# A change to a kernel

A Trainium2 kernel in Tile for eight cores. Each change is traced through the code before it is run; then its result is given, and at the end why.

## The inputs

From the reference program:

~~~python
kernel_name = 'mk_seq_preln_d1_jaxref_r8_865fb7'
~~~

The reference program's inputs, by name, type and shape, before any split over the cores:

~~~text
L0_attn_hidden_states: bfloat16 [8, 256, 256]
L0_attn_wq: bfloat16 [2048, 256]
L0_attn_wk: bfloat16 [512, 256]
L0_attn_wv: bfloat16 [512, 256]
L0_attn_wo: bfloat16 [256, 2048]
L0_attn_wq_s: bfloat16 [2048, 256]
L0_attn_wk_s: bfloat16 [512, 256]
L0_attn_wv_s: bfloat16 [512, 256]
L0_attn_wo_s: bfloat16 [256, 2048]
L0_ffn_gate_kernel: bfloat16 [256, 8]
L0_ffn_w0_kernel: bfloat16 [8, 256, 512]
L0_ffn_w1_kernel: bfloat16 [8, 256, 512]
L0_ffn_wo_kernel: bfloat16 [8, 512, 256]
~~~

## The kernel

This version passes the check below.

~~~python
import numpy as np
import ml_dtypes
from concourse import bass, mybir
from concourse.libnrt import PhysicalAddress, get_dma_mask_from_physical, logical_to_physical_core_id
F32 = mybir.dt.float32
BF = mybir.dt.bfloat16
AF = mybir.ActivationFunctionType
ALU = mybir.AluOpType
MESH = ("core_a", "core_b", "hbm")
SLOTS = 64
def input_shard_spec():
    return {"L0_attn_hidden_states": (MESH, None, None)}
def _consts():
    inv = 1.0 / 500000.0 ** (np.arange(0, 64, 2, dtype=np.float64) / 64)
    ang = np.arange(256, dtype=np.float64)[None, :] * inv[:, None]
    cos = np.tile(np.cos(ang), (4, 1))
    sin = np.tile(np.sin(ang), (4, 1))
    mask = np.where(np.arange(128)[:, None] > np.arange(128)[None, :], -1e30, 0.0)
    tri = np.triu(np.ones((128, 128)))
    slot = np.tile(np.arange(1, SLOTS + 1, dtype=np.float64), (128, 1))
    return np.concatenate([cos, cos, -sin, sin, np.eye(128), mask, mask, mask, mask, tri, slot], axis=1).astype(ml_dtypes.bfloat16)
def _address(arm, rank):
    logical = arm.logical - arm.logical % 8 + rank
    return PhysicalAddress.from_phys(logical_to_physical_core_id(logical, arm.node_id_4) % 128, node_id=arm.node_id_4)
def kernel(tc, ins, outs):
    nc = tc.nc
    x_d = ins["L0_attn_hidden_states"]
    out_d = outs[0]
    cst_d = nc.inline_tensor(_consts(), name="rope_ident")
    groups = [list(range(8))]
    from contextlib import ExitStack
    with ExitStack() as ctx:
        cp = ctx.enter_context(tc.sbuf_pool(name="cp", bufs=1))
        wp = ctx.enter_context(tc.sbuf_pool(name="wp", bufs=1))
        sm = ctx.enter_context(tc.sbuf_pool(name="sm", bufs=2))
        x_sb = cp.tile([128, 2, 256], BF, name="x_sb")
        nc.sync.dma_start(out=x_sb[:], in_=x_d[0].rearrange("(q p) c -> p q c", p=128))
        idt = cp.tile([128, 640], BF, name="idt")
        nc.scalar.dma_start(out=idt[:], in_=cst_d[:, 1024:1664])
        ident = idt[:, 0:128]
        cst = cp.tile([128, 1024], BF, name="cst")
        coscos = cst[:, 0:512].rearrange("p (a b) -> p a b", a=2)
        sinsin = cst[:, 512:1024].rearrange("p (a b) -> p a b", a=2)
        nc.scalar.preload_act_table(AF.Exp)
        wk_n = wp.tile([128, 4, 256], BF, name="wk_n")
        wq_n = [wp.tile([128, 4, 256], BF, name=f"wq_n{b}") for b in range(2)]
        wq_v = ins["L0_attn_wq"][:, :].rearrange("(n b p) c -> n p b c", p=128, n=4)
        nc.scalar.dma_start(out=wk_n[:], in_=ins["L0_attn_wk"][:, :].rearrange("(b p) c -> p b c", p=128))
        for b in range(2):
            nc.scalar.dma_start(out=wq_n[b][:], in_=wq_v[b])
        nc.scalar.dma_start(out=cst[:], in_=cst_d[:, 0:1024])
        wq_p = wp.tile([128, 2048], BF, name="wq_p")
        wq_g = ins["L0_attn_wq"][1024:2048, :].rearrange("(i jh d) c -> i d jh c", i=4, d=32)
        for i in range(4):
            nc.sync.dma_start(out=wq_p[32 * i:32 * i + 32, :].rearrange("p (a c) -> p a c", c=256), in_=wq_g[i])
        wqT = wp.tile([128, 2, 1024], BF, name="wqT")
        wqT1 = wp.tile([128, 16, 128], BF, name="wqT1")
        wvT = wp.tile([128, 2, 512], BF, name="wvT")
        woT = wp.tile([128, 16, 256], BF, name="woT")
        nc.sync.dma_start_transpose(out=wvT[:], in_=ins["L0_attn_wv"][:, :])
        nc.sync.dma_start_transpose(out=wqT1[:], in_=wq_p[:])
        nc.sync.dma_start_transpose(out=woT[:], in_=ins["L0_attn_wo"][:, :])
        gk = cp.tile([128, 2, 8], BF, name="gk")
        nc.sync.dma_start(out=gk[:], in_=ins["L0_ffn_gate_kernel"][:, :].rearrange("(k p) e -> p k e", p=128))
        dsp = cp.tile([128, 128 + SLOTS], BF, name="dsp")
        nc.sync.dma_start(out=dsp[:], in_=cst_d[:, 1664:1792 + SLOTS])
        w0, w1, wo = [], [], []
        for e in range(8):
            for lst, nm, k in ((w0, "w0", 2), (w1, "w1", 2), (wo, "wo", 4)):
                t = wp.tile([128, k, 1024 // k], BF, name=f"{nm}_{e}")
                nc.sync.dma_start(out=t[:], in_=ins[f"L0_ffn_{nm}_kernel"][e].rearrange("(k p) m -> p k m", p=128))
                lst.append(t)
        nhalf = cp.tile([128, 1], F32, name="nhalf")
        nc.gpsimd.memset(nhalf[:], -0.5)
        v_sb = cp.tile([128, 2, 8, 65], BF, name="v_sb")
        nc.gpsimd.memset(v_sb[:, :, :, 64:65], 1.0)
        def stats(src, q):
            st = sm.tile([128, 6], F32, name="st", tag="st", bufs=4)
            mv = sm.tile([128, 2], F32, name="mv", tag="mv", bufs=4)
            rs = sm.tile([128, 1], F32, name="rs", tag="rs", bufs=4)
            nc.vector.bn_stats(out=st[:], in_=src[:, q, :])
            nc.vector.bn_aggr(out=mv[:], in_=st[:])
            nc.vector.tensor_scalar(out=rs[:], in0=mv[:, 1:2], scalar1=1e-5, scalar2=None, op0=ALU.add)
            nc.gpsimd.tensor_tensor(out=rs[:], in0=rs[:], in1=nhalf[:], op=ALU.pow)
            return mv, rs
        def scale(dst, src, q, mv, rs):
            return nc.vector.tensor_scalar(out=dst[:, q, :], in0=src[:, q, :], scalar1=mv[:, 0:1], scalar2=rs[:, 0:1],
                                           op0=ALU.subtract, op1=ALU.mult)
        xn = cp.tile([128, 2, 256], BF, name="xn")
        for q in range(2):
            xn_ins = scale(xn, x_sb, q, *stats(x_sb, q))
        xnT = cp.tile([128, 2, 256], BF, name="xnT")
        wkT = wp.tile([128, 2, 1024 // 2], BF, name="wkT")
        kR = cp.tile([128, 2, 2, 256], BF, name="kR")
        qR = cp.tile([128, 8, 2, 256], BF, name="qR")
        o_sb = cp.tile([128, 2, 2048], BF, name="o_sb")
        oT = cp.tile([128, 2, 16, 128], BF, name="oT")
        x1 = cp.tile([128, 2, 256], F32, name="x1")
        rl_all = cp.tile([128, 16, 4, 1], F32, name="rl_all")
        ones = cp.tile([128, 1], BF, name="ones")
        nc.vector.memset(ones[:], 1.0)
        with tc.psum_pool(name="psA", bufs=2, reuse_waits="tile") as ps, tc.manual_schedule(engines={mybir.EngineType.PE, mybir.EngineType.Pool}):
            turn = [0]
            def mtile(dt, shape):
                if turn[0] is not None:
                    turn[0] += 1
                    if turn[0] % 4 == 0:
                        return ps.tile(shape, dt, name="ma", tag="acc", bufs=1)
                return ps.tile(shape, dt, name="m", tag="m", bufs=3)
            def w_transpose(src):
                m = mtile(BF, [128, 2, 512])
                for cc in range(2):
                    for b in range(4):
                        nc.tensor.transpose(m[:, cc, b * 128:(b + 1) * 128], src[:, b, cc * 128:(cc + 1) * 128], ident)
                return m
            def x_transpose():
                m = mtile(BF, [128, 2, 256])
                for q in range(2):
                    for cc in range(2):
                        nc.tensor.transpose(m[:, cc, q * 128:(q + 1) * 128], xn[:, q, cc * 128:(cc + 1) * 128], ident)
                nc.vector.tensor_copy(out=xnT[:], in_=m[:])
            rope_n = [0]
            def rope(m, dst):
                raw = sm.tile([128, 2, 256], BF, name="raw", tag="raw", bufs=4)
                t1 = sm.tile([128, 2, 256], BF, name="t1", tag="t1", bufs=4)
                t2 = sm.tile([128, 2, 256], BF, name="t2", tag="t2", bufs=4)
                nc.scalar.copy(out=raw[:], in_=m[:])
                nc.vector.tensor_tensor(out=t1[:], in0=raw[:], in1=coscos, op=ALU.mult)
                nc.vector.tensor_tensor(out=t2[:], in0=raw[:, ::-1, :], in1=sinsin, op=ALU.mult)
                rope_n[0] += 1
                eng = nc.gpsimd if 4 <= rope_n[0] <= 8 else nc.vector
                eng.tensor_tensor(out=dst, in0=t1[:], in1=t2[:], op=ALU.add)
            def proj(stat):
                m = mtile(F32, [128, 2, 256])
                for h in range(2):
                    for cc in range(2):
                        nc.tensor.matmul(m[:, h, :], lhsT=stat(h, cc), rhs=xnT[:, cc, :],
                                         start=cc == 0, stop=cc == 1)
                return m
            def wk_block():
                m = w_transpose(wk_n)
                for cc in range(2):
                    for G in range(2):
                        nc.scalar.copy(
                            out=wkT[:, cc, G * 256:(G + 1) * 256].rearrange("p (h i d) -> p i h d", h=2, i=4),
                            in_=m[:, cc, G * 256:(G + 1) * 256].rearrange("p (i h d) -> p i h d", i=4, h=2))
            def wq_block(b):
                m = w_transpose(wq_n[b])
                for cc in range(2):
                    dst = wqT[:, cc, :].rearrange("p (jh i d) -> p i jh d", jh=8, i=4)[:, 2 * b:2 * b + 2]
                    src = m[:, cc, :].rearrange("p (i jh d) -> p i jh d", i=2, jh=8)
                    if cc == 0:
                        nc.scalar.copy(out=dst, in_=src)
                    else:
                        nc.vector.tensor_copy(out=dst, in_=src)
            def q_tile(t):
                def stat(h, cc):
                    if t < 4:
                        c0 = t * 256 + h * 128
                        return wqT[:, cc, c0:c0 + 128]
                    return wqT1[:, (t - 4) * 4 + h * 2 + cc, :]
                rope(proj(stat), qR[:, t])
            def k_tile(G):
                rope(proj(lambda h, cc: wkT[:, cc, G * 256 + h * 128:G * 256 + h * 128 + 128]), kR[:, G])
            def v_proj(kt):
                m = mtile(F32, [128, 512])
                for cc in range(2):
                    nc.tensor.matmul(m[:], lhsT=xnT[:, cc, kt * 128:(kt + 1) * 128], rhs=wvT[:, cc, :],
                                     start=cc == 0, stop=cc == 1)
                nc.scalar.copy(out=v_sb[:, kt, :, 0:64], in_=m[:].rearrange("p (g d) -> p g d", g=8))
            def scores(u):
                G, cols = u
                n = len(cols) * 128
                P = sm.tile([128, 4, 512], BF, name="P", tag="P", bufs=3)
                sp = [ps.tile([128, 2, 512], F32, name="s", tag="s", bufs=2) for _ in range(2)]
                c = 0
                while c < len(cols):
                    t, qt, kt = cols[c]
                    w = 2 if cols[c + 1:c + 2] == [(t, qt + 1, kt)] else 1
                    for h in range(2):
                        for i in range(4):
                            r = slice(32 * i, 32 * i + 32)
                            nc.tensor.matmul(sp[i // 2][:, i % 2, c * 128:(c + w) * 128],
                                             lhsT=kR[r, G, h, kt * 128:(kt + 1) * 128],
                                             rhs=qR[r, t, h, qt * 128:(qt + w) * 128],
                                             start=h == 0 and c == 0, stop=False)
                    c += w
                diag = [c for c, (t, qt, kt) in enumerate(cols) if qt == kt]
                runs = [(0, 4)] if len(diag) == 4 else [(c, 1) for c in diag]
                for i in range(4):
                    for c, w in runs:
                        nc.tensor.matmul(sp[i // 2][:, i % 2, c * 128:(c + w) * 128], lhsT=ident,
                                         rhs=idt[:, 128:128 + w * 128], start=False, stop=c == runs[-1][0])
                for pr in range(2):
                    last_exp[0] = nc.scalar.activation(out=P[:, 2 * pr:2 * pr + 2, 0:n], in_=sp[pr][:, :, 0:n],
                                                       func=AF.Exp, scale=0.125)
                return u, P
            def attend(uP):
                (G, cols), P = uP
                for t, qt in sorted({(t, qt) for t, qt, kt in cols}):
                    o = mtile(F32, [128, 4, 65])
                    for i in range(4):
                        for kt in range(qt + 1):
                            c = cols.index((t, qt, kt)) * 128
                            nc.tensor.matmul(o[:, i, :], lhsT=P[:, i, c:c + 128], rhs=v_sb[:, kt, 4 * G + i, :],
                                             start=kt == 0, stop=kt == qt)
                    rl = rl_all[:, t * 2 + qt]
                    nc.vector.reciprocal(out=rl, in_=o[:, :, 64:65])
                    nc.vector.tensor_tensor(out=o_sb[:, qt, :].rearrange("p (g j d) -> p j g d", g=8, j=4)[:, t % 4, 4 * G:4 * G + 4, :],
                                            in0=o[:, :, 0:64], in1=rl.broadcast_to([128, 4, 64]), op=ALU.mult)
            def chunks(G, jp):
                return [(4 * G + i) * 2 + jp for i in range(4)]
            def o_transpose(G, pairs, dve=False):
                m = mtile(BF, [128, 8, 128])
                for x, (jp, qt) in enumerate(pairs):
                    for k, n in enumerate(chunks(G, jp)):
                        nc.tensor.transpose(m[:, x * 4 + k, :], o_sb[:, qt, n * 128:(n + 1) * 128], ident)
                for x, (jp, qt) in enumerate(pairs):
                    dst = oT[:, qt].rearrange("p (g jp) k -> p jp g k", jp=2)[:, jp, 4 * G:4 * G + 4, :]
                    (nc.scalar.copy if x and not dve else nc.vector.tensor_copy)(out=dst, in_=m[:, x * 4:x * 4 + 4])
            def out_proj(qt, between=None):
                m = mtile(F32, [128, 256])
                for n in range(16):
                    if n == 8 and between:
                        between()
                    nc.tensor.matmul(m[:], lhsT=oT[:, qt, n, :], rhs=woT[:, n, :], start=n == 0, stop=n == 15)
                nc.vector.tensor_tensor(out=x1[:, qt, :], in0=m[:], in1=x_sb[:, qt, :], op=ALU.add)
            def pre_moe(q):
                mv, rs = stats(x1, q)
                nc.vector.tensor_scalar(out=xf[:, q, :], in0=x1[:, q, :], scalar1=mv[:, 0:1], scalar2=None, op0=ALU.subtract)
                nc.vector.tensor_scalar(out=xh[:, q, :], in0=xf[:, q, :], scalar1=rs[:, 0:1], scalar2=None, op0=ALU.mult)
                nc.vector.scalar_tensor_tensor(out=xl[:, q, :], in0=xf[:, q, :], scalar=rs[:, 0:1], in1=xh[:, q, :],
                                               op0=ALU.mult, op1=ALU.subtract)
            def x_tr(q, lo=False):
                src, dst = (xl, xlT) if lo else (xh, xhT)
                m = mtile(BF, [128, 2, 128])
                for cc in range(2):
                    nc.tensor.transpose(m[:, cc, :], src[:, q, cc * 128:(cc + 1) * 128], ident)
                (nc.scalar.copy if lo else nc.vector.tensor_copy)(out=dst[:, q], in_=m[:])
            def gate(q, gather=True):
                m = mtile(F32, [128, 8])
                for n in range(4):
                    nc.tensor.matmul(m[:], lhsT=(xhT, xlT)[n // 2][:, q, n % 2, :], rhs=gk[:, n % 2, :], start=n == 0, stop=n == 3)
                lg = sm.tile([128, 8], F32, name="lg")
                top = sm.tile([128, 8], F32, name="top")
                nc.vector.max(out=top[:], in_=m[:])
                if gather:
                    nc.vector.tensor_scalar(out=sel[:, q, :], in0=m[:], scalar1=top[:, 1:2], scalar2=None, op0=ALU.is_ge)
                nc.vector.tensor_copy(out=lg[:], in_=m[:])
                return lg, top
            def weights(q, lg, top):
                th = sm.tile([128, 2], F32, name="th")
                c1 = sm.tile([128, 8], F32, name="c1")
                nc.vector.tensor_tensor(out=th[:, 0:1], in0=top[:, 0:1], in1=top[:, 1:2], op=ALU.subtract)
                nc.scalar.activation(out=th[:, 0:1], in_=th[:, 0:1], func=AF.Tanh, scale=0.5)
                nc.vector.tensor_scalar(out=th[:, 1:2], in0=th[:, 0:1], scalar1=-0.5, scalar2=0.5, op0=ALU.mult, op1=ALU.add)
                nc.vector.tensor_scalar(out=c1[:], in0=lg[:], scalar1=top[:, 0:1], scalar2=th[:, 0:1],
                                        op0=ALU.is_equal, op1=ALU.mult)
                nc.vector.tensor_scalar(out=comb[:, q, :], in0=lg[:], scalar1=top[:, 1:2], scalar2=th[:, 1:2],
                                        op0=ALU.is_ge, op1=ALU.mult)
                nc.vector.tensor_tensor(out=comb[:, q, :], in0=comb[:, q, :], in1=c1[:], op=ALU.add)
            def pairs(v, q):
                v = v.rearrange("p (a b) -> p a b", b=2)
                return v[:, :, ::-1] if q else v
            def place(q):
                m = mtile(F32, [128, 8])
                nc.tensor.matmul(m[:], lhsT=dsp[:, 0:128], rhs=sel[:, q, :], start=True, stop=True)
                nc.vector.tensor_tensor(out=pos[:, q, :], in0=m[:], in1=sel[:, q, :], op=ALU.mult)
                nc.vector.tensor_tensor(
                    out=Pm[:, q].rearrange("p (a b) k -> p a b k", b=2),
                    in0=dsp[:, 128:128 + SLOTS].unsqueeze(1).unsqueeze(1).broadcast_to([128, 4, 2, SLOTS]),
                    in1=pairs(pos[:, q, :], q).unsqueeze(3).broadcast_to([128, 4, 2, SLOTS]), op=ALU.is_equal)
            def gather(q):
                for cc in range(2):
                    m = mtile(F32, [128, 4, 2, SLOTS])
                    nc.tensor.matmul(m[:].rearrange("p a b k -> p (a b k)"), lhsT=xh[:, q, cc * 128:(cc + 1) * 128],
                                     rhs=Pm[:, q].rearrange("p e k -> p (e k)"), start=True, stop=True)
                    dst = xg[:, cc].rearrange("p (a b) s k -> p a (b s) k", b=2)
                    dst = dst[:, :, 2:0:-1, :] if q else dst[:, :, 0::3, :]
                    for a in range(0, 4, 2 if q else 4):
                        b = a + 2 if q else 4
                        (nc.vector.tensor_copy if cc else nc.scalar.copy)(out=dst[:, a:b], in_=m[:, a:b])
            def unplace(q):
                nc.gpsimd.tensor_tensor(
                    out=Wm[:, q].rearrange("p (a b) k -> p a b k", b=2),
                    in0=Pm[:, q].rearrange("p (a b) k -> p a b k", b=2),
                    in1=pairs(comb[:, q, :], q).unsqueeze(3).broadcast_to([128, 4, 2, SLOTS]), op=ALU.mult)
                m = mtile(BF, [128, 4, 128])
                for a in range(4):
                    nc.tensor.transpose(m[:, a, :], Wm[:, q, 2 * a:2 * a + 2, :].rearrange("p b k -> p (b k)"), ident)
                for b in range(2):
                    r = slice(b * 64, b * 64 + 64)
                    nc.vector.tensor_copy(out=WT[r, q].rearrange("p (a b) t -> p a b t", b=2)[:, :, b ^ q, :], in_=m[r])
            def up(q, e):
                return q, e, act(up_cols(htile(), e, lambda cc: xhT[:, q, cc, :], 0, 128))
            def htile():
                return ps.tile([128, 2, 512], F32, name="h", tag="s", bufs=2)
            def up_cols(h, e, rhs, c0, c1):
                for n, w_ in enumerate((w0, w1)):
                    for mc in range(4):
                        for cc in range(2):
                            nc.tensor.matmul(h[:, n, mc * 128 + c0:mc * 128 + c1], lhsT=w_[e][:, cc, mc * 128:(mc + 1) * 128],
                                             rhs=rhs(cc), start=cc == 0, stop=cc == 1)
                return h
            def slots(e, s0, s1):
                return lambda cc: xg[:, cc, e, s0:s1].rearrange("p s k -> p (s k)")
            def act(h):
                sl = sm.tile([128, 512], BF, name="sl", tag="sl", bufs=3)
                it = sm.tile([128, 4, 128], BF, name="it", tag="it", bufs=3)
                nc.scalar.activation(out=sl[:], in_=h[:, 0, :], func=AF.Silu)
                nc.vector.tensor_tensor(out=it[:].rearrange("p a b -> p (a b)"), in0=h[:, 1, :], in1=sl[:], op=ALU.mult)
                return it
            def up_half(e, q):
                b = (e & 1) ^ q
                h = early[e] if e in early else early.setdefault(e, htile())
                up_cols(h, e, slots(e, b, b + 1), b * 64, b * 64 + 64)
            def up_g(e):
                if e in early:
                    up_half(e, 1)
                    return e, act(early[e])
                return e, act(up_cols(htile(), e, slots(e, 0, 2), 0, 128))
            def down_g(e, it):
                y = mtile(F32, [128, 256])
                for k in range(4):
                    nc.tensor.matmul(y[:], lhsT=it[:, k, :], rhs=wo[e][:, k, :], start=k == 0, stop=k == 3)
                ys = sm.tile([128, 256], BF, name="ys", tag="ys", bufs=3)
                nc.scalar.copy(out=ys[:], in_=y[:])
                return e, ys
            def spread(acc, e, ys):
                for q in range(2):
                    nc.tensor.matmul(acc[:, q, :], lhsT=WT[:, q, e, :], rhs=ys[:], start=e == 0 and q == 0,
                                     stop=e == 7 and q == 1)
            def down(q, e, it):
                y = mtile(F32, [128, 256])
                for k in range(4):
                    nc.tensor.matmul(y[:], lhsT=it[:, k, :], rhs=wo[e][:, k, :], start=k == 0, stop=k == 3)
                nc.vector.scalar_tensor_tensor(out=(ob if e == 7 else x2)[:, q, :], in0=y[:], scalar=comb[:, q, e:e + 1],
                                               in1=(x2 if e else x1)[:, q, :], op0=ALU.mult, op1=ALU.add)
            def checks():
                lim = sm.tile([128, 3], F32, name="lim")
                bad = sm.tile([128, 4], BF, name="bad")
                cnt = cp.tile([1, 2], mybir.dt.int32, name="cnt")
                flat = rl_all[:].rearrange("p a b c -> p (a b c)")
                nc.vector.tensor_reduce(out=lim[:, 0:1], in_=flat, axis=mybir.AxisListType.X, op=ALU.min)
                nc.vector.tensor_reduce(out=lim[:, 1:2], in_=flat, axis=mybir.AxisListType.X, op=ALU.max)
                nc.vector.tensor_scalar(out=bad[:, 0:1], in0=lim[:, 0:1], scalar1=1e-30, scalar2=None, op0=ALU.is_lt)
                nc.vector.tensor_scalar(out=bad[:, 1:2], in0=lim[:, 1:2], scalar1=1e30, scalar2=None, op0=ALU.is_gt)
                nc.vector.tensor_reduce(out=lim[:, 2:3], in_=pos[:], axis=mybir.AxisListType.XY, op=ALU.max)
                nc.vector.tensor_scalar(out=bad[:, 2:3], in0=lim[:, 2:3], scalar1=float(SLOTS), scalar2=None, op0=ALU.is_gt)
                nc.vector.tensor_tensor(out=bad[:, 0:1], in0=bad[:, 0:1], in1=bad[:, 1:2], op=ALU.add)
                nc.vector.tensor_tensor(out=bad[:, 1:2], in0=bad[:, 0:1], in1=bad[:, 2:3], op=ALU.add)
                m = mtile(F32, [1, 2])
                nc.tensor.matmul(m[:], lhsT=ones[:], rhs=bad[:, 0:2], start=True, stop=True)
                nc.vector.tensor_copy(out=cnt[:], in_=m[:])
                return cnt
            def safe_attention():
                for t in range(8):
                    G = t // 4
                    for i in range(4):
                        r = slice(32 * i, 32 * i + 32)
                        c0 = ((4 * G + i) * 4 + t % 4) * 64
                        for qt in range(2):
                            nk = (qt + 1) * 128
                            S = mtile(F32, [128, 256])
                            for h in range(2):
                                nc.tensor.matmul(S[:, 0:nk], lhsT=qR[r, t, h, qt * 128:(qt + 1) * 128], rhs=kR[r, G, h, 0:nk],
                                                 start=h == 0, stop=False)
                            nc.tensor.matmul(S[:, qt * 128:nk], lhsT=idt[:, 128:256], rhs=ident, start=False, stop=True)
                            mx = sm.tile([128, 2], F32, name="mx")
                            nc.vector.tensor_reduce(out=mx[:, 0:1], in_=S[:, 0:nk], axis=mybir.AxisListType.X, op=ALU.max)
                            nc.vector.tensor_scalar(out=mx[:, 1:2], in0=mx[:, 0:1], scalar1=-0.125, scalar2=None, op0=ALU.mult)
                            Ps = sm.tile([128, 2, 128], BF, name="Ps")
                            nc.scalar.activation(out=Ps[:, 0:qt + 1, :].rearrange("p a b -> p (a b)"), in_=S[:, 0:nk], func=AF.Exp,
                                                 bias=mx[:, 1:2], scale=0.125)
                            pm = mtile(BF, [128, 2, 128])
                            pT = sm.tile([128, 2, 128], BF, name="pT")
                            for kt in range(qt + 1):
                                nc.tensor.transpose(pm[:, kt, :], Ps[:, kt, :], ident)
                            nc.vector.tensor_copy(out=pT[:, 0:qt + 1, :], in_=pm[:, 0:qt + 1, :])
                            o = mtile(F32, [128, 65])
                            for kt in range(qt + 1):
                                nc.tensor.matmul(o[:], lhsT=pT[:, kt, :], rhs=v_sb[:, kt, 4 * G + i, :], start=kt == 0, stop=kt == qt)
                            nc.vector.reciprocal(out=mx[:, 0:1], in_=o[:, 64:65])
                            nc.vector.tensor_scalar(out=o_sb[:, qt, c0:c0 + 64], in0=o[:, 0:64], scalar1=mx[:, 0:1], scalar2=None,
                                                    op0=ALU.mult)
                for qt in range(2):
                    for G in range(2):
                        o_transpose(G, [(0, qt), (1, qt)])
                    out_proj(qt)
                    pre_moe(qt)
                    x_tr(qt)
                    x_tr(qt, True)
                    weights(qt, *gate(qt, False))
            def dense_moe():
                for qt in range(2):
                    for e in range(8):
                        down(*up(qt, e))
            last_exp = [None]
            U = [(0, [(t, 0, 0), (t, 1, 0), (t, 1, 1)]) for t in range(4)]
            U.append((1, [(t, 0, 0) for t in range(4, 8)]))
            U += [(1, [(t, 1, kt) for t in (a, a + 1) for kt in range(2)]) for a in (4, 6)]
            xh = cp.tile([128, 2, 256], BF, name="xh")
            xf = cp.tile([128, 2, 256], F32, name="xf")
            xl = cp.tile([128, 2, 256], BF, name="xl")
            xhT = cp.tile([128, 2, 2, 128], BF, name="xhT")
            xlT = cp.tile([128, 2, 2, 128], BF, name="xlT")
            comb = cp.tile([128, 2, 8], F32, name="comb")
            x2 = cp.tile([128, 2, 256], F32, name="x2")
            sel = cp.tile([128, 2, 8], BF, name="sel")
            pos = cp.tile([128, 2, 8], BF, name="pos")
            Pm = cp.tile([128, 2, 8, SLOTS], BF, name="Pm")
            Wm = cp.tile([128, 2, 8, SLOTS], BF, name="Wm")
            xg = cp.tile([128, 2, 8, 2, SLOTS], BF, name="xg")
            WT = cp.tile([128, 2, 8, 128], BF, name="WT")
            nc.gpsimd.memset(WT[:], 0.0)
            ob = cp.tile([128, 2, 256], BF, name="ob")
            every = [cp.tile([128, 7, 256], BF, name=f"every{q}") for q in range(2)]
            junk = cp.tile([128, 512], BF, name="junk")
            nc.vector.memset(junk[:], 0.0)
            jp = ps.tile([128, 2, 512], F32, name="jp", tag="s", bufs=2)
            for n in range(9):
                nc.tensor.matmul(jp[:, n % 2, :], lhsT=junk[:, 0:128], rhs=junk[:], start=True, stop=True)
            with tc.issue_after(xn_ins.ins):
                wk_block()
            x_transpose()
            wq_block(0)
            wq_block(1)
            k_tile(0)
            q_tile(0)
            q_tile(1)
            v_proj(0)
            v_proj(1)
            q_tile(2)
            p0 = scores(U[0])
            q_tile(3)
            p1 = scores(U[1])
            attend(p0)
            k_tile(1)
            q_tile(4)
            p2 = scores(U[2])
            attend(p1)
            q_tile(5)
            q_tile(6)
            q_tile(7)
            p3 = scores(U[3])
            attend(p2)
            o_transpose(0, [(0, 0), (0, 1)])
            p4 = scores(U[4])
            attend(p3)
            p5 = scores(U[5])
            o_transpose(0, [(1, 0), (1, 1)])
            attend(p4)
            p6 = scores(U[6])
            o_transpose(1, [(0, 0), (1, 0)], True)
            attend(p5)
            with tc.issue_after(last_exp[0].ins):
                nc.scalar.preload_act_table(AF.Silu)
                attend(p6)
                out_proj(0, lambda: o_transpose(1, [(0, 1), (1, 1)]))
                pre_moe(0)
                with tc.high_priority():
                    out_proj(1)
                    pre_moe(1)
                x_tr(0)
                x_tr(0, True)
                g0 = gate(0)
                place(0)
                with tc.high_priority():
                    x_tr(1)
                    x_tr(1, True)
                    g1 = gate(1)
                gather(0)
                weights(0, *g0)
                early = {}
                up_half(0, 0)
                with tc.high_priority():
                    place(1)
                up_half(1, 0)
                with tc.high_priority():
                    gather(1)
                weights(1, *g1)
                cnt = checks()
                turn[0] = None
                acc = ps.tile([128, 2, 256], F32, name="acc", tag="acc", bufs=1)
                hs, ys = [], []
                for e in range(8):
                    hs.append(up_g(e))
                    if e == 1:
                        unplace(0)
                    if e == 2:
                        unplace(1)
                    if len(hs) > 1:
                        ys.append(down_g(*hs[-2]))
                    if len(ys) > 2:
                        spread(acc, *ys[-3])
                    if e == 4:
                        with tc.high_priority():
                            E = mybir.EngineType
                            engines = [E.PE, E.Activation, E.DVE, E.Pool]
                            n_redo = nc.values_load(cnt[0:1, 1:2], engines=engines, min_val=0, max_val=512)
                ys.append(down_g(*hs[-1]))
                for y in ys[-3:]:
                    spread(acc, *y)
                for q in range(2):
                    nc.vector.tensor_tensor(out=ob[:, q, :], in0=acc[:, q, :], in1=x1[:, q, :], op=ALU.add)
                with tc.If(n_redo > 0, preferred_fallthrough_block=False):
                    n_unsafe = nc.values_load(cnt[0:1, 0:1], engines=engines, min_val=0, max_val=256)
                    with tc.If(n_unsafe > 0):
                        safe_attention()
                    dense_moe()
            with tc.collective(replica_groups=groups, shared_outs=[h[:] for h in every], sems=2) as cc:
                for arm in tc.SwitchCoreId([mybir.EngineType.Pool, mybir.EngineType.SP], n=128):
                    rank = arm.logical % 8
                    root = _address(arm, 0)
                    if rank:
                        for q in range(2):
                            cc.remote_dma(every[q][:, rank - 1, :], ob[:, q, :], remote_sem=cc.sems[q], pid=root.pnc,
                                          routing_id=root.rid, dma_engine_mask=get_dma_mask_from_physical(arm.pa.phys, root.phys))
                    else:
                        nc.sync.dma_start(out=out_d[0].rearrange("(q p) d -> p q d", p=128), in_=ob[:])
                        cc.wait_entry_barrier(synchronizes=[h[:] for h in every])
                        total = sum(get_dma_mask_from_physical(_address(arm, r).phys, arm.pa.phys).bit_count() for r in range(1, 8))
                        for q in range(2):
                            cc.wait_inc(cc.sems[q], total, acquire=[every[q][:]])
                            nc.sync.dma_start(out=out_d[1:8, q * 128:(q + 1) * 128, :].rearrange("r p d -> p r d"), in_=every[q][:])
~~~

## The check

Each version is built for the chip and then run in the instruction-level simulator with its race detector on. The run must end, and the outputs must be finite and agree with the reference within bounds. A version can fail by a data race, a semaphore race, a deadlock, NaN or inf, wrong values, a read of memory that it has not written, or a refusal by the build. The simulator fills memory that was never written with NaN and refuses most reads of bytes that still belong to an earlier tile. Tile gives a tile its slot at its first write; tiles of one tag take their slots in the order in which the code first writes them, while other ready work may be reordered; a deadlock over slots is found when the kernel is built.

## Change 1, to the kernel above

~~~diff
--- before.py
+++ after.py
@@ -218,17 +218,21 @@
                 for x, (jp, qt) in enumerate(pairs):
                     dst = oT[:, qt].rearrange("p (g jp) k -> p jp g k", jp=2)[:, jp, 4 * G:4 * G + 4, :]
                     (nc.scalar.copy if x and not dve else nc.vector.tensor_copy)(out=dst, in_=m[:, x * 4:x * 4 + 4])
-            def out_proj(qt, between=None):
-                m = mtile(F32, [128, 256])
-                for n in range(16):
-                    if n == 8 and between:
-                        between()
-                    nc.tensor.matmul(m[:], lhsT=oT[:, qt, n, :], rhs=woT[:, n, :], start=n == 0, stop=n == 15)
-                nc.vector.tensor_tensor(out=x1[:, qt, :], in0=m[:], in1=x_sb[:, qt, :], op=ALU.add)
-            def pre_moe(q):
+            proj_out = {}
+            def out_proj(qt, n0=0, n1=16):
+                if n0 == 0:
+                    proj_out[qt] = mtile(F32, [128, 256])
+                for n in range(n0, n1):
+                    nc.tensor.matmul(proj_out[qt][:], lhsT=oT[:, qt, n, :], rhs=woT[:, n, :], start=n == 0, stop=n == 15)
+            def residual(qt):
+                nc.vector.tensor_tensor(out=x1[:, qt, :], in0=proj_out[qt][:], in1=x_sb[:, qt, :], op=ALU.add)
+            def center(q):
                 mv, rs = stats(x1, q)
                 nc.vector.tensor_scalar(out=xf[:, q, :], in0=x1[:, q, :], scalar1=mv[:, 0:1], scalar2=None, op0=ALU.subtract)
+                return rs
+            def high(q, rs):
                 nc.vector.tensor_scalar(out=xh[:, q, :], in0=xf[:, q, :], scalar1=rs[:, 0:1], scalar2=None, op0=ALU.mult)
+            def low(q, rs):
                 nc.vector.scalar_tensor_tensor(out=xl[:, q, :], in0=xf[:, q, :], scalar=rs[:, 0:1], in1=xh[:, q, :],
                                                op0=ALU.mult, op1=ALU.subtract)
             def x_tr(q, lo=False):
@@ -237,18 +241,20 @@
                 for cc in range(2):
                     nc.tensor.transpose(m[:, cc, :], src[:, q, cc * 128:(cc + 1) * 128], ident)
                 (nc.scalar.copy if lo else nc.vector.tensor_copy)(out=dst[:, q], in_=m[:])
-            def gate(q, gather=True):
+            def logits(q):
                 m = mtile(F32, [128, 8])
                 for n in range(4):
                     nc.tensor.matmul(m[:], lhsT=(xhT, xlT)[n // 2][:, q, n % 2, :], rhs=gk[:, n % 2, :], start=n == 0, stop=n == 3)
-                lg = sm.tile([128, 8], F32, name="lg")
+                return m
+            def top2(m):
                 top = sm.tile([128, 8], F32, name="top")
                 nc.vector.max(out=top[:], in_=m[:])
-                if gather:
-                    nc.vector.tensor_scalar(out=sel[:, q, :], in0=m[:], scalar1=top[:, 1:2], scalar2=None, op0=ALU.is_ge)
+                return top
+            def select(q, m, top):
+                nc.vector.tensor_scalar(out=sel[:, q, :], in0=m[:], scalar1=top[:, 1:2], scalar2=None, op0=ALU.is_ge)
+            def weights(q, m, top):
+                lg = sm.tile([128, 8], F32, name="lg")
                 nc.vector.tensor_copy(out=lg[:], in_=m[:])
-                return lg, top
-            def weights(q, lg, top):
                 th = sm.tile([128, 2], F32, name="th")
                 c1 = sm.tile([128, 8], F32, name="c1")
                 nc.vector.tensor_tensor(out=th[:, 0:1], in0=top[:, 0:1], in1=top[:, 1:2], op=ALU.subtract)
@@ -262,11 +268,13 @@
             def pairs(v, q):
                 v = v.rearrange("p (a b) -> p a b", b=2)
                 return v[:, :, ::-1] if q else v
-            def place(q):
+            def count(q):
                 m = mtile(F32, [128, 8])
                 nc.tensor.matmul(m[:], lhsT=dsp[:, 0:128], rhs=sel[:, q, :], start=True, stop=True)
+                return m
+            def place(q, m):
                 nc.vector.tensor_tensor(out=pos[:, q, :], in0=m[:], in1=sel[:, q, :], op=ALU.mult)
-                nc.vector.tensor_tensor(
+                (nc.vector if q else nc.gpsimd).tensor_tensor(
                     out=Pm[:, q].rearrange("p (a b) k -> p a b k", b=2),
                     in0=dsp[:, 128:128 + SLOTS].unsqueeze(1).unsqueeze(1).broadcast_to([128, 4, 2, SLOTS]),
                     in1=pairs(pos[:, q, :], q).unsqueeze(3).broadcast_to([128, 4, 2, SLOTS]), op=ALU.is_equal)
@@ -337,22 +345,19 @@
                 nc.vector.scalar_tensor_tensor(out=(ob if e == 7 else x2)[:, q, :], in0=y[:], scalar=comb[:, q, e:e + 1],
                                                in1=(x2 if e else x1)[:, q, :], op0=ALU.mult, op1=ALU.add)
             def checks():
-                lim = sm.tile([128, 3], F32, name="lim")
-                bad = sm.tile([128, 4], BF, name="bad")
-                cnt = cp.tile([1, 2], mybir.dt.int32, name="cnt")
-                flat = rl_all[:].rearrange("p a b c -> p (a b c)")
-                nc.vector.tensor_reduce(out=lim[:, 0:1], in_=flat, axis=mybir.AxisListType.X, op=ALU.min)
-                nc.vector.tensor_reduce(out=lim[:, 1:2], in_=flat, axis=mybir.AxisListType.X, op=ALU.max)
-                nc.vector.tensor_scalar(out=bad[:, 0:1], in0=lim[:, 0:1], scalar1=1e-30, scalar2=None, op0=ALU.is_lt)
-                nc.vector.tensor_scalar(out=bad[:, 1:2], in0=lim[:, 1:2], scalar1=1e30, scalar2=None, op0=ALU.is_gt)
                 nc.vector.tensor_reduce(out=lim[:, 2:3], in_=pos[:], axis=mybir.AxisListType.XY, op=ALU.max)
                 nc.vector.tensor_scalar(out=bad[:, 2:3], in0=lim[:, 2:3], scalar1=float(SLOTS), scalar2=None, op0=ALU.is_gt)
-                nc.vector.tensor_tensor(out=bad[:, 0:1], in0=bad[:, 0:1], in1=bad[:, 1:2], op=ALU.add)
                 nc.vector.tensor_tensor(out=bad[:, 1:2], in0=bad[:, 0:1], in1=bad[:, 2:3], op=ALU.add)
                 m = mtile(F32, [1, 2])
                 nc.tensor.matmul(m[:], lhsT=ones[:], rhs=bad[:, 0:2], start=True, stop=True)
                 nc.vector.tensor_copy(out=cnt[:], in_=m[:])
-                return cnt
+            def check_rows():
+                flat = rl_all[:].rearrange("p a b c -> p (a b c)")
+                nc.vector.tensor_reduce(out=lim[:, 0:1], in_=flat, axis=mybir.AxisListType.X, op=ALU.min)
+                nc.vector.tensor_reduce(out=lim[:, 1:2], in_=flat, axis=mybir.AxisListType.X, op=ALU.max)
+                nc.vector.tensor_scalar(out=bad[:, 2:3], in0=lim[:, 0:1], scalar1=1e-30, scalar2=None, op0=ALU.is_lt)
+                nc.vector.tensor_scalar(out=bad[:, 1:2], in0=lim[:, 1:2], scalar1=1e30, scalar2=None, op0=ALU.is_gt)
+                nc.vector.tensor_tensor(out=bad[:, 0:1], in0=bad[:, 2:3], in1=bad[:, 1:2], op=ALU.add)
             def safe_attention():
                 for t in range(8):
                     G = t // 4
@@ -387,10 +392,14 @@
                     for G in range(2):
                         o_transpose(G, [(0, qt), (1, qt)])
                     out_proj(qt)
-                    pre_moe(qt)
+                    residual(qt)
+                    rs = center(qt)
+                    high(qt, rs)
+                    low(qt, rs)
                     x_tr(qt)
                     x_tr(qt, True)
-                    weights(qt, *gate(qt, False))
+                    m = logits(qt)
+                    weights(qt, m, top2(m))
             def dense_moe():
                 for qt in range(2):
                     for e in range(8):
@@ -405,6 +414,9 @@
             xhT = cp.tile([128, 2, 2, 128], BF, name="xhT")
             xlT = cp.tile([128, 2, 2, 128], BF, name="xlT")
             comb = cp.tile([128, 2, 8], F32, name="comb")
+            lim = cp.tile([128, 3], F32, name="lim")
+            bad = cp.tile([128, 4], BF, name="bad")
+            cnt = cp.tile([1, 2], mybir.dt.int32, name="cnt")
             x2 = cp.tile([128, 2, 256], F32, name="x2")
             sel = cp.tile([128, 2, 8], BF, name="sel")
             pos = cp.tile([128, 2, 8], BF, name="pos")
@@ -456,30 +468,43 @@
             with tc.issue_after(last_exp[0].ins):
                 nc.scalar.preload_act_table(AF.Silu)
                 attend(p6)
-                out_proj(0, lambda: o_transpose(1, [(0, 1), (1, 1)]))
-                pre_moe(0)
-                with tc.high_priority():
+                ET = mybir.EngineType
+                early = {}
+                with tc.manual_schedule(engines={ET.PE, ET.Pool, ET.DVE, ET.Activation}):
+                    out_proj(0, 0, 8)
+                    check_rows()
+                    o_transpose(1, [(0, 1), (1, 1)])
+                    out_proj(0, 8)
+                    residual(0)
                     out_proj(1)
-                    pre_moe(1)
-                x_tr(0)
-                x_tr(0, True)
-                g0 = gate(0)
-                place(0)
-                with tc.high_priority():
+                    r0 = center(0)
+                    high(0, r0)
+                    residual(1)
+                    x_tr(0)
+                    low(0, r0)
+                    r1 = center(1)
+                    x_tr(0, True)
+                    l0 = logits(0)
+                    t0 = top2(l0)
+                    high(1, r1)
+                    select(0, l0, t0)
+                    low(1, r1)
                     x_tr(1)
+                    c0 = count(0)
                     x_tr(1, True)
-                    g1 = gate(1)
-                gather(0)
-                weights(0, *g0)
-                early = {}
-                up_half(0, 0)
-                with tc.high_priority():
-                    place(1)
-                up_half(1, 0)
-                with tc.high_priority():
+                    place(0, c0)
+                    l1 = logits(1)
+                    t1 = top2(l1)
+                    select(1, l1, t1)
+                    c1 = count(1)
+                    place(1, c1)
+                    gather(0)
                     gather(1)
-                weights(1, *g1)
-                cnt = checks()
+                    up_half(0, 0)
+                    up_half(1, 0)
+                    weights(0, l0, t0)
+                    weights(1, l1, t1)
+                    checks()
                 turn[0] = None
                 acc = ps.tile([128, 2, 256], F32, name="acc", tag="acc", bufs=1)
                 hs, ys = [], []
~~~

### Trace

1. The diff, hunk by hunk.
 - `out_proj` is split by column range. Its PSUM tile sits in `proj_out`, and the add moves to `residual`. `pre_moe` becomes `center`, `high`, `low` over `x1`, `xf`, `xh`, `xl`.
 - `gate` becomes `logits`, `top2`, `select`. `weights` now copies `m` into `lg` itself, so the logits stay in PSUM longer.
 - `place` is split into `count` and `place`. For q=0 the `is_equal` writing `Pm` goes to Pool.
 - `checks` is split into `check_rows` and `checks`. `lim` and `bad` become `cp` tiles.
 - `safe_attention` uses the new helpers.
 - The tail sequence is reordered inside a nested `tc.manual_schedule(engines={ET.PE, ET.Pool, ET.DVE, ET.Activation})`. The `high_priority` blocks there are gone.

2. `out_proj`. `out_proj(0, 0, 8)` creates the tile and runs n=0..7 with `start=n == 0`. `out_proj(0, 8)` has n0=8, makes no tile, and ends with `stop=n == 15`. Between them come the transposes of `o_transpose(1, [(0, 1), (1, 1)])`. Could a transpose clear bits of the open group? The Trainium skill says a clear covers one bank, and the transposes write another tile in another bank, so the partial sum survives.
 The operands for n=0..7 are g=0..3, written by the two earlier `o_transpose(0, ...)` calls. For n=8..15 at qt=0 they come from `o_transpose(1, [(0, 0), (1, 0)], True)`. `out_proj(1)` follows the qt=1 transposes. All are written.

3. PSUM tags. "s" is 2 buffers of 4 KiB (4 banks), "m" is 3 banks, "acc" is 1: eight, unchanged. Which tiles land on "acc" follows `turn`. Counting calls:
 - Projections and attention: wk 1, x 2, wq 3-4, k0 5, q0-q1 6-7, v 8-9, q2-q3 10-11, p0 12-13, k1 14, q4 15, p1 16-17, q5-q7 18-20, p2 21-22, o_transpose 23, p3 24-25, o_transpose 26, p4 27-30, o_transpose 31, p5 32-33, p6 34-35.
 - The new tail: out_proj(0) 36 (acc), o_transpose 37, out_proj(1) 38, x_tr(0) 39, its low half 40 (acc), l0 41, x_tr(1) 42, count(0) 43, x_tr(1) low 44 (acc), l1 45, count(1) 46, gather(0) 47 and 48 (acc), gather(1) 49 and 50, checks 51.

4. Can "acc" jam? Tile 36 is last read by `residual(0)`, before 40 is written. 40 is copied by ScalarE before 44. 44 is copied before 48. 48 is copied by VectorE in `gather(0)`, before the final `acc` tile's first write in `spread`. Each release precedes the next first write in code order, so one slot is enough.

5. Can "m" jam? This is the serious question, since l0 (41) and l1 (45) live until `weights` at the end, and all four engines keep code order. At each first write, the earlier "m" tiles that still have a reader later in the code:
 - 37, 38, 39: none after `residual(1)`; 38 is read by it before 39 is written.
 - 41: none. 42: l0. 43: l0, as 42's VectorE copy already stands in `x_tr(1)`.
 - 45: l0, since 43's only reader, the `pos` multiply in `place(0, c0)`, precedes it.
 - 46: l0 and l1. 47: l0 and l1, because `place(1, c1)` has read 46.
 - 49: l0 and l1, with 47 copied by ScalarE in `gather(0)`. 50: l0 and l1, with 49 copied.
 - 51: none, as both `weights` calls come first.
 At most two are pinned and three slots exist, so one always rotates. This relies on a slot being taken from a free pool. If slots turned strictly in a ring, 45 would fall on 41's slot, and l0 would be released only by `weights(0, l0, t0)`, behind readers of l1: a cycle. The description of slot allocation is a free pool, so the question closes, with some residue.

6. "s" slots. `up_half(0, 0)` and `up_half(1, 0)` take both after U[6]'s exponentials. `up_g(0)` reuses `early[0]` and its `act` frees it; no new htile precedes that. Closed.

7. Cross-engine order. In the manual block every data dependence points backward in the code: `high(0, r0)` waits for Pool's `pow` from `center(0)`, `high(1, r1)` for that of `center(1)`, `place(0)`'s Pool write for the VectorE `pos`. Pool's sequence is pow, pow, is_equal. No engine waits on something queued behind itself.
 The nested manual scope repeats PE and Pool from the outer one; how the builder treats nesting is not printed. VectorE work of `attend(p6)` precedes the block, and later work depends on it.

8. The Pool `is_equal`. The operands are `dsp`, `pos` and `Pm`, all bf16 in SBUF, so the rule against Pool touching PSUM holds: PSUM is read only by the VectorE multiply that makes `pos`. The shape is [128, 4, 2, 64], three free dims, and for q=0 `pairs` gives no reversed step. `unplace` gives Pool the same rank with a broadcast operand. Whether Pool takes this comparison as a tensor_tensor op the Trainium skill does not say; nothing printed excludes it. Slot numbers 1..64 and counts up to 128 are exact in bf16. `gather(0)` and `unplace(0)` read the tile `Pm` through tracked dependencies.

9. Flags. `check_rows` writes `lim` columns 0 and 1, uses `bad[:, 2:3]` as scratch, then `bad0 = bad2 + bad1`. Later `checks` overwrites column 2 with the slot overflow and sets `bad1 = bad0 + bad2`. Does the stale scratch leak? No: `is_gt` rewrites column 2 first. The matmul over columns 0:2 gives the same two counts as before.
 `rl_all` is complete when read: t*2+qt covers 0..15 through p0..p6, all before `check_rows`. `cnt` is written in `checks` before the loads at e == 4.

10. Remaining reads. `top` has 2 buffers for t0 and t1; `lg`, `th`, `c1` also 2, and `rs` 4 for r0 and r1. `select(0)` precedes `count(0)`; `select(1)` precedes `count(1)`. The outer `c0`, `c1` do not disturb the locals of the same name inside functions. `up_half(0, 0)` reads xg for e=0, s=0, and `up_half(1, 0)` for e=1, s=1, both written by `gather(0)` through `0::3`. `early` is defined before the block.

11. `safe_attention`. `out_proj(qt)` defaults to 0..16 and creates a fresh tile; `residual`, `center`, `high`, `low` follow in data order. `weights(qt, m, top2(m))` reads logits already made. With `turn[0] = None` each tile takes "m", and few are live at once. `sel` is not touched, as before. Closed.

12. Weighing. Values and sources match the earlier arithmetic. The riskiest new access is the late PSUM read `nc.vector.tensor_copy(out=lg[:], in_=m[:])` in `weights`, which pins two of three "m" slots; `place(1, c1)` standing before `gather(0)` frees the third. Lesser risks are the slot policy, the nested manual scope and the Pool comparison. No fault is established, so a pass is forecast.

Verdict before the run: it passes the check (chance of passing: 82 in 100).

### Result

The version was refused by the build.

~~~text
AssertionError: tensor_tensor on nc.gpsimd: is_equal with in0 dt.bfloat16, in1 dt.bfloat16 and out dt.bfloat16 has no Pool-engine datapath: with a floating-point out the Pool engine runs only pow, or add, subtract and mult on floating-point inputs (neuron-cc: NCC_IBIR766 "the Pool engine only supports pow/add/subtract/mult for float TensorTensor", or NCC_IXCG966 / NCC_IXCG083 when in0 is a 32- or 64-bit integer); use nc.vector.tensor_tensor
~~~

## Trying a fix

Step 8 of the trace looked at this very instruction and left open whether Pool takes the comparison. The message settles it: `is_equal` with bfloat16 in0 (`dsp`), in1 (`pos`) and out (`Pm`) has no Pool datapath. The line `(nc.vector if q else nc.gpsimd).tensor_tensor(` sends q=0 there.

~~~diff
--- before.py
+++ after.py
@@ -275,5 +275,5 @@
             def place(q, m):
                 nc.vector.tensor_tensor(out=pos[:, q, :], in0=m[:], in1=sel[:, q, :], op=ALU.mult)
-                (nc.vector if q else nc.gpsimd).tensor_tensor(
+                nc.vector.tensor_tensor(
                     out=Pm[:, q].rearrange("p (a b) k -> p a b k", b=2),
                     in0=dsp[:, 128:128 + SLOTS].unsqueeze(1).unsqueeze(1).broadcast_to([128, 4, 2, SLOTS]),
~~~

Both halves of `Pm` are now compared on VectorE, as before the change, so the refusal is gone. Pool's other operations are `pow` and `mult` on floats. VectorE's code order gains one instruction whose input `pos` precedes it on the same engine. No tile or slot is added. What remains are risks the refusal could hide: the nested manual schedule and the logits pinned in "m", at most two of three slots. Chance of passing: 85 in 100.

The patched version passed the check.

The run confirms that the q=0 comparison on Pool caused the refusal and that the rest of the change passes, in simulation and not on a chip. The patch cures the fault. It gives up the change's move of that work to Pool. The forecast's "Pool's other operations are `pow` and `mult` on floats" leaves out the `ALU.add` that `rope` sends to `nc.gpsimd` for its fourth to eighth calls.

## Why change 1 failed

The deciding rule comes from the message. In a tensor_tensor with a floating-point out, the Pool engine runs only pow, or add, subtract and mult on floating-point inputs. No schedule, slot or value enters into it. Before the change the comparison stood on `nc.vector.tensor_tensor` for both q, and that protected it.

On a chip. The build refuses this version, so no program exists and nothing reaches a chip.

The trace in hindsight. Step 8 went wrong. It checked dtype, memory space and rank, then closed with "nothing printed excludes it", which settles a legality question on the absence of a rule. Its support, that `unplace` gives Pool "the same rank", concerns shape and leaves out the op, which is `mult` there. The printed code gave a warning, though no proof: every tensor_tensor on Pool in the passing kernel is pow, mult or add, and every `is_equal` stands on VectorE. The new pair of op and engine had no precedent. The limit itself is stated by the message.

Step 12 listed "the Pool comparison" among lesser risks, below the slot policy; it should have led.

The refusal came before step 5's slot question could show. The patched version keeps `l0` and `l1` live until `weights` with the same tile order and passes, so the feared cycle of a strict ring does not arise. The nested `manual_schedule` of step 7 also stands in the patched version.

To carry over. When a change moves an elementwise tensor_tensor to Pool, check the op together with the dtypes: with a floating-point out, the build accepts only pow, or add, subtract and mult on floating-point inputs, so a tensor_tensor comparison with such an out must stay on VectorE.
